# A change to a kernel

A Trainium2 kernel in raw Bass. Each change is traced through the code before it is run; then its result is given, and at the end why.

## The inputs

From the reference program:

~~~python
kernel_name = 'mk_flamingo_gated_d1_seqx_r4_9675d2'
~~~

The reference program's inputs, by name, type and shape:

~~~text
x: float32 [4, 1024, 256]
ctx_768: float32 [4, 64, 192]
mask_BxS2_bk0: bool [4, 64]
g_xattn: float32 [1]
g_ffn: float32 [1]
L0_xattn_ln_x_g: float32 [192]
L0_xattn_ln_x_b: float32 [192]
L0_xattn_ln_l_g: float32 [256]
L0_xattn_ln_l_b: float32 [256]
L0_xattn_qn_g: float32 [64]
L0_xattn_kn_g: float32 [64]
L0_xattn_Wq: float32 [256, 256]
L0_xattn_Wkv: float32 [512, 192]
L0_xattn_Wlkv: float32 [512, 256]
L0_xattn_Wo: float32 [256, 256]
L0_xattn_bo: float32 [256]
L0_ffn_w_router: float32 [256, 8]
L0_ffn_w1: float32 [8, 256, 1024]
L0_ffn_b1: float32 [8, 1024]
L0_ffn_w2: float32 [8, 1024, 256]
L0_ffn_b2: float32 [8, 256]
~~~

## The kernel

This version passes the check below. Parts that the changes do not touch are left out, as marked.

~~~python
from contextlib import ExitStack
import concourse.bass as bass
from concourse import mybir
F32 = mybir.dt.float32
F32R = mybir.dt.float32r
BF16 = mybir.dt.bfloat16
I32 = mybir.dt.int32
U8 = mybir.dt.uint8
ALU = mybir.AluOpType
ACT = mybir.ActivationFunctionType
AX = mybir.AxisListType.X
P = 128
def flamingo_gated_layer(nc, x, ctx_768, mask, g_xattn, g_ffn, ln_x_g, ln_x_b, ln_l_g, ln_l_b, qn_g, kn_g,
                         Wq, Wkv, Wlkv, Wo, bo, w_router, w1, b1, w2, b2, out):
    B, S, D = x.shape
# ... lines 16 to 18 left out
    NE = w_router.shape[1]
    HID = w1.shape[2]
    T = S // P
    NT = T + 1
    EC = D // P
    PAIRS = H // 2
    PC = 3 * P
    HALF = S // 2
    HT = T // 2
    KT = NT
    WINDOWS = PAIRS * B
    UNITS = 2 * KT
    GROUPS = UNITS // 2
    NG = WINDOWS * GROUPS
    TILES = WINDOWS * NT
    RING = 4
    LEAD = 7
    BLOCK = 32
    EPS, RMS_EPS = 1e-5, 1e-8
    SCALE = float(DH) ** -0.5
    SAFE = 60.0
    TM = 256
    MH = TM // P
    NTOK = B * S
    REGION = NTOK + TM
    ROW = D + 2
# ... lines 45 to 51 stand in the diff
        pad_at = persistent.enter_context(nc.sbuf_tensor("pad_at", [P, NE], I32))
        tile_count = persistent.enter_context(nc.sbuf_tensor("tile_count", [P, 1], I32))
        tile_row = persistent.enter_context(nc.sbuf_tensor("tile_row", [P, NTILES], I32))
        tile_switch = persistent.enter_context(nc.sbuf_tensor("tile_switch", [P, NTILES], I32))
        b1_raw = persistent.enter_context(nc.sbuf_tensor("b1_raw", [P, HC], F32))
        b2_raw = persistent.enter_context(nc.sbuf_tensor("b2_raw", [P, D], F32))
        ident = persistent.enter_context(nc.sbuf_tensor("ident", [P, P], F32))
        lnf = persistent.enter_context(nc.sbuf_tensor("lnf", [P, 2, HALF], F32))
        xr = persistent.enter_context(nc.sbuf_tensor("xr", [P, T, D], F32))
        xn = persistent.enter_context(nc.sbuf_tensor("xn", [P, T, D], F32))
        Q1 = persistent.enter_context(nc.sbuf_tensor("Q1", [P, H, S], F32R))
        K1 = persistent.enter_context(nc.sbuf_tensor("K1", [P, H, S + P], F32R))
        flat = lambda a: a[:].rearrange("p a b -> p (a b)")
        xrow = flat(lnf)[:, 0:MH * ROW].rearrange("p (m r) -> p m r", m=MH)
        x_loaded = persistent.enter_context(nc.semaphore("x_loaded"))
        w1_raw = flat(xr).rearrange("p (c h) -> p c h", c=EC)
        w2_raw = flat(xn).rearrange("p (c d) -> p c d", c=HC)
        w1_hi, w1_lo = (flat(Q1)[:, k * EC * HID:(k + 1) * EC * HID].rearrange("p (c h) -> p c h", c=EC) for k in range(2))
        w2_hi, w2_lo = (flat(K1)[:, k * HC * D:(k + 1) * HC * D].rearrange("p (c d) -> p c d", c=HC) for k in range(2))
        w1_parts = [tuple(w[:, :, k * HID // 2:(k + 1) * HID // 2] for w in (w1_raw, w1_hi, w1_lo)) for k in range(2)]
        w2_parts = [tuple(w[:, k * HC // 2:(k + 1) * HC // 2, :] for w in (w2_raw, w2_hi, w2_lo)) for k in range(2)]
        with ExitStack() as ctx:
            def sb(name, shape, dt=F32):
                return ctx.enter_context(nc.sbuf_tensor(name, shape, dt))
            def sem(name):
                return ctx.enter_context(nc.semaphore(name))
            w_hi = sb("w_hi", [P, EC, PAIRS * PC], F32R)
            w_lo = sb("w_lo", [P, EC, PAIRS * PC], F32R)
            wo = sb("wo", [P, EC, D])
# ... lines 81 to 96 left out
            bo_row = sb("bo_row", [P, D])
            tbo = sb("tbo", [P, D])
            shift = sb("shift", [P, 1])
            minus_half = sb("minus_half", [P, 16])
            iota_i = sb("iota_i", [P, 16], I32)
# ... lines 102 to 112 left out
            xb = sb("xb", [P, 2, T, D])
            ln_hi = sb("ln_hi", [P, EC, S], F32R)
            ln_lo = sb("ln_lo", [P, EC, S], F32R)
# ... lines 116 to 124 left out
            p_ring = sb("p_ring", [P, RING, S])
            o_sb = sb("o_sb", [P, 2, HALF])
            den = sb("den", [P, S])
            den_inv = sb("den_inv", [P, HALF // BLOCK])
            att = sb("att", [P, PAIRS, S])
            yT = sb("yT", [P, EC, S])
# ... lines 131 to 151 left out
            slot_i = sb("slot_i", [P, 2, T], I32)
            tiles_i = sb("tiles_i", [P, NE], I32)
            tiles = sb("tiles", [P, NE])
            ends = sb("ends", [P, NE])
            jump = sb("jump", [P, NE])
            tile_i = sb("tile_i", [P, NTILES], I32)
# ... lines 158 to 207 left out
            den_step = sem("den_step")
            den_ready = sem("den_ready")
            att_ready = sem("att_ready")
            o_done = sem("o_done")
            x2_stored = sem("x2_stored")
            st2_ready = sem("st2_ready")
            mv2_ready = sem("mv2_ready")
            var2_ready = sem("var2_ready")
            rstd2_ready = sem("rstd2_ready")
            y_ready = sem("y_ready")
            y2_ready = sem("y2_ready")
            yT_done = sem("yT_done")
            logits_done = sem("logits_done")
            route = sem("route")
            ez_ready = sem("ez_ready")
            chosen_ready = sem("chosen_ready")
            rank_done = sem("rank_done")
            base_ready = sem("base_ready")
# ... lines 226 to 232 stand in the diff
            first_cut = sem("first_cut")
            pads_known = sem("pads_known")
            rows_known = sem("rows_known")
            pads_filled = sem("pads_filled")
            passed = sem("passed")
            NCONST = 16
            NPOOL = 16
            ROUTE = 19
            CUTS = 6
            block = ctx.enter_context(nc.Block())
            def tile_at(g):
                c = g + LEAD
                return c if NT <= c < TILES else None
            def turned_at(g):
                c = g + LEAD - 1
                return c if NT <= c < TILES else None
            def mid_uses(w, i):
                b = w // 2
# ... lines 251 to 278 left out
                        yield g % 2, name
                for n, name in enumerate(tail_uses):
                    yield n % 2, name
            bank_of, before = {}, {}
            for k, name in bank_uses():
                bank_of[name] = k
                before[name] = sum(bank_of[other] == k for other in before)
            def bank(name):
                return psF[bank_of[name]]
            def wait_bank_free(pe, name):
                if before[name] > 0:
                    pe.wait_ge(bank_read[bank_of[name]], before[name])
            def wait_bank_read(eng, name):
                eng.wait_ge(bank_read[bank_of[name]], before[name] + 1)
            def load_sequence(sp, b):
                sp.dma_start(xr[:], x[b].rearrange("(t p) d -> p t d", p=P)).then_inc(seq_loaded, 16)
                sp.dma_start(cr[:], ctx_768[b]).then_inc(seq_loaded, 16)
                sp.dma_start(mask_u8[:], mask[b:b + 1].rearrange("a s -> s a")).then_inc(seq_loaded, 16)
# ... lines 297 to 303 stand in the diff
            def turned_heads(c):
                f, t = divmod(c, NT)
                n = P if t < T else SC
                ps = bank(("tile", c))
                return ps[:, 0:n], ps[:, P:P + n], f % 2, slice(t * P, t * P + n), t < T
            def norm_group(i):
                if i == 4:
                    return lnf[:, 0, 0:2 * SC].rearrange("p (c n) -> p c n", c=2), lc_hi[:, :, 0:SC], lc_lo[:, :, 0:SC]
                hb, c = divmod(i, EC)
                cols = slice(hb * HALF, (hb + 1) * HALF)
                return lnf[:, i % 2, :], ln_hi[:, c, cols], ln_lo[:, c, cols]
            def weight_groups():
                for c in range(EC):
                    for pair in range(PAIRS):
                        cols = slice(pair * PC, (pair + 1) * PC)
                        yield psS[c][:, pair, 0:PC], w_hi[:, c, cols], w_lo[:, c, cols]
                for c in range(2):
                    yield psO[c][:], wc_hi[:, c, :], wc_lo[:, c, :]
            @block.sync
            def _(sp):
                load_sequence(sp, 0)
                sp.dma_start(wst_q, Wq.rearrange("(b p) e -> p b e", p=P)).then_inc(weights_loaded, 16)
                sp.dma_start(wst_l, Wlkv.rearrange("(b p) e -> p b e", p=P)).then_inc(weights_loaded, 16)
                sp.dma_start(wst_c[:, :, 0:DC], Wkv.rearrange("(b p) e -> p b e", p=P)).then_inc(weights_loaded, 16)
                sp.dma_start(wst_o, Wo.rearrange("(b p) e -> p b e", p=P)).then_inc(weights_loaded, 16)
                sp.wait_ge(pool_const, 2)
                column = lambda v: v.rearrange("(d a) -> d a", a=1)
                wide = lambda v: v.rearrange("(a d) -> a d", a=1)
                for dst, src in (
                    (gl[:], ln_l_g.rearrange("(c p) -> p c", p=P)), (bl[:], ln_l_b.rearrange("(c p) -> p c", p=P)),
                    (gx[:, 0:1], column(ln_x_g[0:P])), (bx[:, 0:1], column(ln_x_b[0:P])),
                    (gx[0:DC - P, 1:2], column(ln_x_g[P:DC])), (bx[0:DC - P, 1:2], column(ln_x_b[P:DC])),
                    (qg[0:DH, :], column(qn_g)), (qg[DH:P, :], column(qn_g)),
                    (kg[0:DH, :], column(kn_g)), (kg[DH:P, :], column(kn_g)),
                    (qg_row[:], wide(qn_g).to_broadcast([P, DH])), (kg_row[:], wide(kn_g).to_broadcast([P, DH])),
                    (gate_raw[:, 0:1], wide(g_xattn).to_broadcast([P, 1])),
                    (gate_raw[:, 1:2], wide(g_ffn).to_broadcast([P, 1])),
                    (bo_row[:], wide(bo).to_broadcast([P, D])),
                    (router[:], w_router.rearrange("(c p) e -> p c e", p=P)),
                ):
# ... lines 344 to 352 stand in the diff
                    sp.wait_ge(mask_ready, b)
                    load_sequence(sp, b)
                    if b >= 2:
                        store_tokens(sp, b - 2)
                sp.wait_ge(xn_ready, B * 3)
                sp.wait_ge(xb_ready, B * 2)
                sp.dma_start(w1_raw, w1[0].rearrange("(c p) h -> p c h", p=P)).then_inc(raw_loaded, 16)
                sp.wait_ge(xT_done, B * 5)
                sp.dma_start(w2_raw, w2[0].rearrange("(c p) d -> p c d", p=P)).then_inc(raw_loaded, 16)
                store_tokens(sp, B - 2)
                store_tokens(sp, B - 1)
                sp.wait_ge(pads_known, 1)
                for e in range(NE):
                    at = sp.value_load(pad_at[0:1, e:e + 1], min_val=0, max_val=NE * REGION - TM)
                    sp.dma_start(routed[bass.ds(at, TM)].rearrange("(m p) r -> p m r", p=P), pad_rows[:]).then_inc(pads_filled, 16)
                sp.wait_ge(pads_filled, 16 * NE)
                sp.wait_ge(rows_known, 1)
                row = sp.value_load(tile_row[0:1, 0:1], min_val=0, max_val=NE * REGION - TM)
# ... lines 371 to 377 stand in the diff
                for a, value in ((gx, 0.0), (bx, 0.0), (ident, 0.0), (tri, 1.0), (ones, 1.0), (minus_half, -0.5), (pad_rows, 0.0),
                                 (var_in, 1.0), (base, 0.0)):
                    pool.memset(a[:], value).then_inc(pool_const, 1)
                pool.wait_ge(pool_const, 4)
                pool.affine_select(out=ident[:], in_=ident[:], compare_op=ALU.not_equal, fill=1.0, base=0,
                                   pattern=[[-1, P]], channel_multiplier=1).then_inc(ident_ready, 1)
                pool.affine_select(out=tri[:], in_=tri[:], compare_op=ALU.is_gt, fill=0.0, base=0,
                                   pattern=[[1, P]], channel_multiplier=-1).then_inc(ident_ready, 1)
                for a, value in ((wst_c[:, :, DC:2 * P], 0.0), (cn[:, DC:2 * P], 0.0), (lc_hi[:, :, SC:P], 0.0), (lc_lo[:, :, SC:P], 0.0),
                                 (K1[:, :, S + SC:S + P], 0.0), (V[:], 1.0)):
                    pool.memset(a if a.dtype == F32 else a.bitcast(F32), value).then_inc(pool_const, 1)
                pool.wait_ge(pool_const, NPOOL - 1)
                pool.memset(V[SC:P, T:2 * KT:KT, :], 0.0).then_inc(pool_const, 1)
                pool.wait_ge(pool_const, NPOOL)
                pool.iota(iota_i[:, 0:8], [[1, 8]], base=0, channel_multiplier=0).then_inc(iota_done, 1)
                pool.iota(iota_i[:, 8:16], [[P, 8]], base=0, channel_multiplier=1).then_inc(iota_done, 1)
                pool.iota(tile_i[:], [[1, NTILES]], base=0, channel_multiplier=0).then_inc(iota_done, 1)
                pool.engine_nop().then_inc(zero_ready, 1)
# ... lines 396 to 407 left out
                def residual(b, half):
                    if half == 0:
                        pool.wait_ge(seq_loaded, b * 48 + 48)
                        if b >= 2:
                            pool.wait_ge(x2_stored, (b - 1) * 16)
                            pool.wait_ge(y_ready, (b - 1) * T)
                    t = slice(half * HT, (half + 1) * HT)
                    pool.tensor_tensor(xb[:, b % 2, t, :], xr[:, t, :], tbo[:].unsqueeze(1).to_broadcast([P, HT, D]),
                                       ALU.add).then_inc(xb_ready, 1)
                def scatter(b, part):
# ... lines 418 to 420 left out
                    for t in range(part * 2, part * 2 + 2):
                        for k in range(2):
                            pool.indirect_dma_start(routed, bass.IndirectOffsetOnAxis(ap=slot_i[:, k, t:t + 1], axis=0),
                                                    rows[k][:, t, :], None,
                                                    bounds_check=NE * REGION - 1).then_inc(scattered, 16)
                def second_rows(b):
                    pool.wait_ge(y_ready, b * T + T)
                    pool.tensor_copy(rows[1][:, :, 0:D], rows[0][:, :, 0:D]).then_inc(y2_ready, 1)
# ... lines 429 to 459 left out
            def _(act):
# ... lines 461 to 561 left out
                act.activation(rows[1][:, :, 0:D], rows[0][:, :, 0:D], ACT.Copy).then_inc(y2_ready, 1)
                act.wait_ge(raw_loaded, 64)
                for raw, hi, _ in w1_parts + w2_parts:
                    act.activation(hi, raw, ACT.Copy).then_inc(first_hi_ready, 1)
            @block.vector
            def _(dve):
# ... lines 568 to 573 left out
                def norm_variance(b):
# ... lines 575 to 579 left out
                    dve.tensor_scalar(var_in[:, 0:T], mv[:, 0:T, 1], 1.0 + EPS, EPS * EPS, ALU.mult, ALU.add)
                    dve.tensor_scalar(var_in[0:SC, T:NT], mv[0:SC, T, 1:2], EPS, None, ALU.add).then_inc(var_ready, 1)
                def norm_rows(b, part):
                    if part == 0:
# ... lines 584 to 586 left out
                        dve.tensor_scalar(cn[:, 0:DC], cr[:], mv[0:SC, T, 0:1], rstd[0:SC, T:NT], ALU.subtract,
                                          ALU.mult).then_inc(xn_ready, 1)
                    for t in range(part * HT, part * HT + HT):
                        ins = dve.tensor_scalar(xn[:, t, :], xr[:, t, :], mv[:, t, 0:1], rstd[:, t:t + 1], ALU.subtract, ALU.mult)
                    ins.then_inc(xn_ready, 1)
                def mask_to_bias(b):
                    m = mask_bias[:, b % 2:b % 2 + 1]
                    dve.tensor_scalar(m, mask_u8[:], 3e38, -3e38, ALU.mult, ALU.add).then_inc(mask_cut, 1)
# ... lines 595 to 600 left out
                def mean_squares(c):
# ... lines 602 to 605 left out
                    dve.tensor_reduce(ss[0:p, c % 2, h], sq[0:p, c % 2, n].rearrange("p (h d) -> p h d", d=DH),
                                      AX, ALU.add).then_inc(ss_ready, 1)
                    dve.wait_ge(ss_ready, c + 1)
                    dve.tensor_scalar(ssm[0:p, c % 2, h], ss[0:p, c % 2, h], 1.0 / DH, RMS_EPS * RMS_EPS, ALU.mult,
                                      ALU.max).then_inc(ssm_ready, 1)
                def scale_heads(c):
# ... lines 612 to 616 left out
                    dve.tensor_tensor(
                        qkd[0:p, c % 2, n].rearrange("p (h d) -> p h d", d=DH),
                        bank(("tile", c))[0:p, n].rearrange("p (h d) -> p h d", d=DH),
                        rr[0:p, c % 2, h].unsqueeze(2).to_broadcast([p, heads, DH]), ALU.mult).then_inc(qkd_ready, 1)
                def heads_lo(c):
                    q_src, k_src, f, cols, with_q = turned_heads(c)
                    dve.wait_ge(qk_hi_ready, c + 1)
                    if with_q:
                        dve.scalar_tensor_tensor(out=q_lo[:, f, cols], in0=q_src, scalar=gqk[:, 0:1],
                                                 in1=q_hi[:, f, cols].bitcast(F32), op0=ALU.mult, op1=ALU.subtract)
# ... lines 627 to 633 left out
                def quotients(k, odd):
# ... lines 635 to 648 left out
                    dve.tensor_tensor(att[v, pair, n * HALF:(n + 1) * HALF], o_sb[v, odd, :], den[v, cols],
                                      ALU.mult).then_inc(att_ready, 1)
                def residual(b, q):
# ... lines 652 to 654 left out
                    for n in range(2):
                        xt = xb[:, b % 2, 2 * q + n, :]
                        ins = dve.scalar_tensor_tensor(out=xt, in0=bank(name)[:, n * D:(n + 1) * D], scalar=gate[:, 0:1], in1=xt,
                                                       op0=ALU.mult, op1=ALU.add)
                    ins.then_inc(bank_read[bank_of[name]], 1)
                def second_stats(b, q):
                    wait_bank_read(dve, ("out", b, q))
                    for t in (2 * q, 2 * q + 1):
                        dve.bn_stats(st2[:, t, :], xb[:, b % 2, t, :]).then_inc(st2_ready, 1)
                def second_variance(b):
# ... lines 665 to 669 left out
                    dve.tensor_scalar(var2[:], mv2[:, :, 1], EPS, None, ALU.add).then_inc(var2_ready, 1)
                def normed_rows(b, part):
                    if part == 0:
                        dve.wait_ge(rstd2_ready, b + 1)
                    for t in range(part * HT, part * HT + HT):
                        dve.tensor_scalar(rows[0][:, t, 0:D], xb[:, b % 2, t, :], mv2[:, t, 0:1], rstd2[:, t:t + 1], ALU.subtract,
                                          ALU.mult).then_inc(y_ready, 1)
# ... lines 677 to 693 left out
                def router_softmax(b):
                    then_step = stepper(b, 2)
                    dve.wait_ge(ez_ready, b + 1)
                    then_step(dve.tensor_reduce(psum_[:], pe_[:], AX, ALU.add))
                    then_step(dve.reciprocal(psum_[:], psum_[:]))
                    then_step(dve.tensor_tensor(prob[:], pe_[:], wide(psum_[:]), ALU.mult))
                def router_largest(b, k):
# ... lines 701 to 703 left out
                    then_step(dve.scalar_tensor_tensor(out=cand[:], in0=eq[:], scalar=-float(NE), in1=experts, op0=ALU.mult,
                                                       op1=ALU.add))
                    then_step(dve.tensor_reduce(pick[:, k, :], cand[:], AX, ALU.min))
                    then_step(dve.tensor_tensor(hot[:, k], cand[:], wide(pick[:, k, :]), ALU.is_equal))
                    if k == 0:
                        then_step(dve.scalar_tensor_tensor(out=prob2[:], in0=hot[:, 0], scalar=-2.0, in1=prob[:], op0=ALU.mult,
                                                           op1=ALU.add))
                def router_rows(b):
                    then_step = stepper(b, 16)
                    dve.tensor_tensor(chosen[:].rearrange("p (t e) -> p t e", t=T), hot[:, 0], hot[:, 1],
                                      ALU.add).then_inc(chosen_ready, 1)
                    for k in range(2):
                        dve.tensor_scalar(rows[k][:, :, D:D + 1].rearrange("p t a -> p (t a)"), token_id[:], 0.0, None, ALU.add)
                        ins = dve.tensor_scalar(rows[k][:, :, D + 1:D + 2].rearrange("p t a -> p (t a)"), top[:, k, :], gate[:, 1:2],
                                                None, ALU.mult)
                    then_step(ins)
                    dve.tensor_scalar(token_id[:], token_id[:], float(S), None, ALU.add)
                def router_slots(b):
# ... lines 722 to 724 left out
                    for t in range(T):
                        dve.tensor_tensor(base[:, t + 1, :], base[:, t, :], bank(name)[:, D + t * NE:D + (t + 1) * NE],
                                          ALU.add).then_inc(base_ready, 1)
                        dve.wait_ge(base_ready, b * (T + 2) + (t + 1))
                    dve.tensor_tensor(slot[:], bank(name)[:, 0:T * NE].rearrange("p (t e) -> p t e", t=T), base[:, 0:T, :],
                                      ALU.add).then_inc(bank_read[bank_of[name]], 1)
                    wait_bank_read(dve, name)
                    then_step(dve.tensor_tensor(slot[:], slot[:], region0[:].unsqueeze(1).to_broadcast([P, T, NE]), ALU.add))
                    then_step(dve.tensor_tensor(slot_hot[:], hot[:], slot[:].unsqueeze(1).to_broadcast([P, 2, T, NE]), ALU.mult))
                    dve.tensor_reduce(slot_f[:], slot_hot[:], AX, ALU.add).then_inc(base_ready, 1)
# ... lines 735 to 746 left out
                dve.tensor_scalar(region0[:], iota_i[:, 0:8], float(REGION), None, ALU.mult).then_inc(dve_const, 1)
                for n, (src, hi, lo) in enumerate(weight_groups()):
                    dve.wait_ge(w_hi_ready, n + 1)
                    dve.tensor_tensor(lo, src, hi.bitcast(F32), ALU.subtract).then_inc(w_ready, 1)
                norm_rows(0, 0)
                norm_rows(0, 1)
                dve.wait_ge(consts_loaded, 16 * NCONST)
                dve.tensor_tensor(qg_row[:], qg_row[:], kg_row[:], ALU.mult).then_inc(dve_const, 1)
                dve.scalar_tensor_tensor(out=gqk[:], in0=qg[:], scalar=SCALE, in1=kg[:], op0=ALU.mult,
                                         op1=ALU.mult).then_inc(dve_const, 1)
                dve.wait_ge(dve_const, 2)
                dve.tensor_reduce(shift[:], qg_row[:], AX, ALU.max, apply_absolute_value=True).then_inc(dve_const, 1)
                dve.wait_ge(gate_ready, 1)
                dve.tensor_scalar(tbo[:], bo_row[:], gate[:, 0:1], None, ALU.mult).then_inc(dve_const, 1)
                dve.wait_ge(dve_const, 4)
                dve.tensor_scalar(shift[:], shift[:], -SCALE * DH, SAFE, ALU.mult, ALU.add).then_inc(dve_const, 1)
                dve.wait_ge(dve_const, 6)
# ... lines 764 to 770 stand in the diff
                for i in range(5):
                    norm_lo(0, i)
                for c in range(NT + 1):
                    if c < NT:
                        mean_squares(c)
                    if c >= 1:
                        heads_lo(c - 1)
                    if c < NT:
                        scale_heads(c)
                for g in range(NG):
                    w, i = divmod(g, GROUPS)
                    b = w // 2
                    even, past, more = w % 2 == 0, b >= 1, b + 1 < B
                    if not even and past and i == 0:
                        router_logits(b - 1)
                    if not even and past and i == 1:
                        router_softmax(b - 1)
                    if not even and past and i == 5:
# ... lines 789 to 858 left out
                dve.tensor_tensor(pad_at[:], count, region0[:], ALU.add).then_inc(pads_known, 1)
                then_plan(dve.tensor_scalar(tiles_i[:], count, float(TM - 1), None, ALU.add))
                then_plan(dve.tensor_scalar(tiles_i[:], tiles_i[:], TM.bit_length() - 1, None, ALU.arith_shift_right))
                then_plan(dve.tensor_scalar(tiles[:], tiles_i[:], 1.0, None, ALU.max))
                dve.tensor_scalar(jump[:], tiles[:], -float(TM), float(REGION), ALU.mult, ALU.add)
                then_plan(dve.tensor_copy(ends[:, 0:1], tiles[:, 0:1]))
                for e in range(1, NE):
                    then_plan(dve.tensor_tensor(ends[:, e:e + 1], ends[:, e - 1:e], tiles[:, e:e + 1], ALU.add))
                then_plan(dve.tensor_tensor(begun[:], wide_e(tile_id[:]), wide_t(ends[:]), ALU.is_ge))
                then_plan(dve.tensor_tensor(jumped[:], begun[:], wide_t(jump[:]), ALU.mult))
                then_plan(dve.tensor_reduce(row_f[:], jumped[:], AX, ALU.add))
                then_plan(dve.scalar_tensor_tensor(out=row_f[:], in0=tile_id[:], scalar=float(TM), in1=row_f[:], op0=ALU.mult,
                                                   op1=ALU.add))
                dve.tensor_copy(tile_row[:], row_f[:]).then_inc(rows_known, 1)
                dve.tensor_reduce(expert_f[:], begun[:, :, 0:NE - 1], AX, ALU.add)
                then_plan(dve.tensor_scalar(tile_id[:], tile_id[:], 1.0, None, ALU.add))
                then_plan(dve.tensor_tensor(begun[:], wide_e(tile_id[:]), wide_t(ends[:]), ALU.is_equal))
                then_plan(dve.tensor_reduce(last_f[:], begun[:, :, 0:NE - 1], AX, ALU.add))
                dve.tensor_copy(tile_count[:], ends[:, NE - 1:NE])
                then_plan(dve.scalar_tensor_tensor(out=tile_switch[:], in0=expert_f[:], scalar=1.0, in1=last_f[:], op0=ALU.add,
                                                   op1=ALU.mult))
                for k, (raw, hi, lo) in enumerate(w1_parts + w2_parts):
                    dve.wait_ge(first_hi_ready, k + 1)
                    dve.tensor_tensor(lo, raw, hi.bitcast(F32), ALU.subtract).then_inc(first_cut, 1)
            @block.tensor
            def _(pe):
# ... lines 885 to 896 left out
                for c in range(EC):
                    for j in range(2):
                        turned.append((psF[1][:, c * D + j * P:c * D + (j + 1) * P], wst_o[:, j, c * P:(c + 1) * P], 6))
                for n, (dst, src, part) in enumerate(turned):
                    ins = pe.transpose(dst, src, ident[:])
                    if n + 1 == len(turned) or turned[n + 1][2] != part:
                        ins.then_inc(wT_done, 1)
                def passes(o, parts):
                    for n, (l, r) in enumerate(parts):
                        ins = pe.matmul(o, l, r, start=(n == 0), stop=(n == len(parts) - 1))
                    return ins
                def turn_norm(b, i):
                    name = ("norm", b, i)
                    wait_bank_free(pe, name)
                    if i < 4:
                        hb, c = divmod(i, EC)
                        pe.wait_ge(xn_ready, b * 3 + (hb + 2))
                        for t in range(HT):
                            ins = pe.transpose(bank(name)[:, t * P:(t + 1) * P], xn[:, hb * HT + t, c * P:(c + 1) * P], ident[:])
                    else:
                        pe.wait_ge(xn_ready, b * 3 + 1)
                        for c in range(2):
                            ins = pe.transpose(bank(name)[:, c * SC:(c + 1) * SC], cn[:, c * P:(c + 1) * P], ident[0:SC, 0:SC])
# ... lines 920 to 941 left out
                def turn_heads(c):
                    p, first = (P, 0) if c % NT < T else (SC, 1)
                    pe.wait_ge(qkd_ready, c + 1)
                    for j in range(first, 2):
                        ins = pe.transpose(bank(("tile", c))[:, j * P:j * P + p], qkd[0:p, c % 2, j * P:(j + 1) * P], ident[0:p, 0:p])
                    ins.then_inc(qkT_done, 1)
                def turn_rows(b, j):
# ... lines 949 to 952 left out
                    for t in range(HT):
                        ins = pe.transpose(bank(name)[:, t * P:(t + 1) * P], rows[0][:, hb * HT + t, c * P:(c + 1) * P], ident[:])
# ... lines 955 to 963 left out
                def ranks(b):
# ... lines 965 to 968 left out
                    pe.matmul(bank(name)[:, D:D + T * NE], ones[:], chosen[:], start=True, stop=True).then_inc(rank_done, 1)
                def project_out(b, q):
# ... lines 971 to 973 left out
                    for n in range(2):
                        t = 2 * q + n
                        ins = passes(bank(name)[:, n * D:(n + 1) * D], [(att[:, c, t * P:(t + 1) * P], wo[:, c, :]) for c in range(EC)])
# ... lines 977 to 1024 left out
                    w, i = divmod(g, GROUPS)
                    for u in (2 * g, 2 * g + 1):
                        scores(u)
                    if i != 5:
                        tile_steps(g)
                    if g >= 1:
                        values(2 * g - 2)
                    if i == 5:
                        tile_steps(g)
                    for name in mid_uses(w, i):
                        use(name)
                    if g >= 1:
                        values(2 * g - 1)
                    for name in late_uses(w, i):
                        use(name)
                values(2 * NG - 2)
                values(2 * NG - 1)
                for name in tail_uses:
# ... lines 1043 to 1050 stand in the diff
    TM = MH * P
    REGION = routed.shape[0] // NE
    NTOK = REGION - TM
    NQ = HC // 2
    tile_count, tile_row, tile_switch = plan
    b1_raw, b2_raw, w1_raw, w2_raw = raw
    w1_parts, w2_parts = parts
    (w1_hi, w1_lo), (w2_hi, w2_lo) = cut_weights
    NTILES = tile_row.shape[1]
    with ExitStack() as ctx:
        def sb(name, shape, dt=F32):
            return ctx.enter_context(nc.sbuf_tensor(name, shape, dt))
        def sem(name):
            return ctx.enter_context(nc.semaphore(name))
        b1_col = sb("b1_col", [P, HC])
        b2_row = sb("b2_row", [P, D])
        xT_hi = sb("xT_hi", [P, EC, TM], F32R)
        xT_lo = sb("xT_lo", [P, EC, TM], F32R)
        g32 = sb("g32", [P, 2, 2 * TM])
        g_hi = sb("g_hi", [P, HC, TM], F32R)
# ... lines 1071 to 1077 stand in the diff
        psX = ctx.enter_context(nc.psum_tensor("psX", [P, EC, TM], F32))
        psY = [ctx.enter_context(nc.psum_tensor(f"psY{i}", [P, 512], F32)) for i in range(MH)]
        xT_done = sem("xT_done2")
        meta_taken = sem("meta_taken")
        meta_moved = sem("meta_moved")
        xT_hi_ready = sem("xT_hi_ready")
        xT_ready = sem("xT_ready")
        raw_loaded = sem("raw_loaded2")
        w_hi_ready = sem("w_hi_ready2")
        w1_ready = sem("w1_ready")
        w2_ready = sem("w2_ready")
        w_cut = sem("w_cut")
        b1_taken = sem("b1_taken")
        h_done = sem("h_done")
        gelu_done = sem("gelu_done")
        g_hi_ready = sem("g_hi_ready")
        g_ready = sem("g_ready")
# ... lines 1095 to 1103 stand in the diff
            return eng.value_load(tile_switch[0:1, bass.ds(t, 1)], min_val=0, max_val=NE - 1)
        def count_of(eng):
            return eng.value_load(tile_count[0:1, 0:1], min_val=1, max_val=NTILES)
        block = ctx.enter_context(nc.Block())
        @block.sync
        def _(sp):
            def load(t):
                row = sp.value_load(tile_row[0:1, bass.ds(t, 1)], min_val=0, max_val=NE * REGION - TM)
                sp.wait_ge(xT_done, t + 1)
                sp.wait_ge(meta_taken, t + 1)
                sp.dma_start(xrow, routed[bass.ds(row, TM)].rearrange("(m p) r -> p m r", p=P)).then_inc(x_loaded, 16)
            tiles = count_of(sp)
            with sp.Fori(1, NTILES) as t, sp.If(t < tiles):
# ... lines 1117 to 1134 stand in the diff
            load_expert(1)
            tiles = count_of(pool)
            with pool.Fori(0, NTILES) as t, pool.If(t < tiles):
                expert = next_expert(pool, t)
# ... lines 1139 to 1148 stand in the diff
                        pool.sem_inc(passed, 1)
                        pool.wait_ge(w2_ready, t * 2 + 4)
                        pool.sem_inc(passed, 1)
                        pool.wait_ge(w_cut, expert + 1)
# ... lines 1153 to 1158 stand in the diff
            act.sem_inc(w_hi_ready, PARTS)
            def turned_hi(t):
                act.wait_ge(xT_done, t + 2)
                act.activation(xT_hi[:], psX[:], ACT.Copy).then_inc(xT_hi_ready, 1)
            act.activation(b1_col[:], b1_raw[:], ACT.Copy).then_inc(b1_taken, 1)
            turned_hi(0)
            act.wait_ge(b1_taken, 1)
            tiles = count_of(act)
            with act.Fori(0, NTILES) as t, act.If(t < tiles):
                for c in range(HC):
                    q = c // 2
                    if c % 2 == 0:
                        act.wait_ge(h_done, t * HC + (c + 2))
                        act.wait_ge(g_ready, t * NQ + (q - 1 + NQ))
                    act.activation(g32[:, q % 2, (c % 2) * TM:(c % 2 + 1) * TM], psH[q][:, (c % 2) * TM:(c % 2 + 1) * TM],
                                   ACT.Gelu_apprx_tanh, bias=b1_col[:, c:c + 1]).then_inc(gelu_done, 1)
                with act.If(t + 1 < tiles):
                    turned_hi(t + 1)
                expert = next_expert(act, t)
                with act.If(expert > 0):
                    act.wait_ge(raw_loaded, expert * 64)
                    for raw, hi, _ in w1_parts:
                        act.activation(hi, raw, ACT.Copy).then_inc(w_hi_ready, 1)
                    act.wait_ge(gelu_done, t * HC + 2 * HC)
                    act.sem_inc(passed, 1)
                    act.activation(b1_col[:], b1_raw[:], ACT.Copy).then_inc(b1_taken, 1)
                    act.wait_ge(y_done, t * MH + MH)
                    for raw, hi, _ in w2_parts:
# ... lines 1187 to 1195 stand in the diff
            dve.sem_inc(g_ready, NQ)
            dve.sem_inc(y_read, 1)
            def turned_lo(t):
                dve.wait_ge(xT_hi_ready, t + 1)
                dve.tensor_tensor(xT_lo[:], psX[:], xT_hi[:].bitcast(F32), ALU.subtract).then_inc(xT_ready, 1)
            def take_meta(t):
                dve.wait_ge(x_loaded, t * 16 + 16)
                dve.tensor_copy(meta_next[:], xrow[:, :, D:ROW]).then_inc(meta_taken, 1)
            def cut(parts, first, ready):
                for k, (raw, hi, lo) in enumerate(parts):
                    dve.wait_ge(w_hi_ready, first + (k + 1))
                    dve.tensor_tensor(lo, raw, hi.bitcast(F32), ALU.subtract).then_inc(ready, 1)
            def results(t):
                for m in range(MH):
# ... lines 1210 to 1226 stand in the diff
                for q in range(NQ):
                    dve.wait_ge(gelu_done, t * HC + (2 * q + 2 + HC))
                    g = g32[:, q % 2, :].rearrange("p (c n) -> p c n", c=2)
                    dve.tensor_copy(g_hi[:, 2 * q:2 * q + 2, :], g).then_inc(g_hi_ready, 1)
                    dve.wait_ge(g_hi_ready, t * NQ + (q + 1))
                    dve.tensor_tensor(g_lo[:, 2 * q:2 * q + 2, :], g, g_hi[:, 2 * q:2 * q + 2, :].bitcast(F32),
                                      ALU.subtract).then_inc(g_ready, 1)
                dve.wait_ge(meta_taken, t + 2)
                dve.tensor_copy(meta_now[:], meta_next[:]).then_inc(meta_moved, 1)
                dve.wait_ge(meta_moved, t + 1)
                dve.sem_inc(passed, 1)
# ... lines 1238 to 1243 stand in the diff
                    results(t)
                    dve.tensor_copy(b2_row[:], b2_raw[:]).then_inc(w_cut, 1)
                    cut(w2_parts, expert * PARTS + len(w1_parts), w2_ready)
                    dve.wait_ge(w_cut, expert + 1)
                    dve.sem_inc(passed, 1)
                with dve.Else():
                    dve.sem_inc(w1_ready, 2)
                    dve.sem_inc(w2_ready, 2)
                    results(t)
        @block.tensor
        def _(pe):
            pe.sem_inc(xT_done, 1)
            def turn(t):
                pe.wait_ge(x_loaded, t * 16 + 16)
                for c in range(EC):
                    for m in range(MH):
                        ins = pe.transpose(psX[:, c, m * P:(m + 1) * P], xrow[:, m, c * P:(c + 1) * P], ident[:])
                ins.then_inc(xT_done, 1)
            def first_layer(t):
                pe.wait_ge(xT_ready, t + 1)
                for c in range(HC):
# ... lines 1265 to 1269 left out
                    o = psH[q][:, (c % 2) * TM:(c % 2 + 1) * TM]
                    f = slice(c * P, (c + 1) * P)
                    parts = [p for k in range(EC) for p in ((w1_hi[:, k, f], xT_hi[:, k, :]), (w1_hi[:, k, f], xT_lo[:, k, :]),
                                                            (w1_lo[:, k, f], xT_hi[:, k, :]))]
                    for n, (l, r) in enumerate(parts):
                        ins = pe.matmul(o, l, r, start=(n == 0), stop=(n == len(parts) - 1))
                    ins.then_inc(h_done, 1)
            def second_layer(t):
                pe.wait_ge(y_read, t + 1)
                for q in range(NQ):
# ... lines 1280 to 1282 left out
                    for m in range(MH):
                        cols = slice(m * P, (m + 1) * P)
                        for c in (2 * q, 2 * q + 1):
                            for n, (l, r) in enumerate(((g_hi, w2_hi), (g_hi, w2_lo), (g_lo, w2_hi))):
                                ins = pe.matmul(psY[m][:, 0:D], l[:, c, cols], r[:, c, :], start=(c == 0 and n == 0),
# ... lines 1288 to 1291 left out
            tiles = count_of(pe)
            with pe.Fori(0, NTILES) as t, pe.If(t < tiles):
                first_layer(t)
                with pe.If(t + 1 < tiles):
# ... lines 1296 to 1300 left out
def kernel(**inputs):
# ... lines 1302 to 1306 left out
    for name in _INS:
        a = np.ascontiguousarray(inputs[name])
        arrays[f"in_{name}"] = a
        args.append(nc.dram_tensor(f"in_{name}", a.shape, mybir.dt.from_np(a.dtype), kind="ExternalInput").ap())
    shape = inputs["x"].shape
    out = nc.dram_tensor("out", shape, F32, kind="ExternalOutput").ap()
# ... lines 1313 to 1315 left out
~~~

## The check

Each version is built for the chip and then run in the instruction-level simulator with its race detector on. The run must end, and the outputs must be finite and agree with the reference within bounds. A version can fail by a data race, a semaphore race, a deadlock, NaN or inf, wrong values, a read of memory that it has not written, or a refusal by the build. The simulator fills memory that was never written with NaN and refuses most reads of bytes that still belong to an earlier tile.

## Change 1, to the kernel above

~~~diff
--- before.py
+++ after.py
@@ -45,7 +45,6 @@
     HC = HID // P
     NTILES = 2 * NTOK // TM + NE - 1
     routed = nc.dram_tensor("routed", (NE * REGION, ROW), F32).ap()
-    total = nc.dram_tensor("total", (NTOK + TM, D), F32).ap()
     persistent = ExitStack()
     with persistent, nc.allow_non_contiguous_dma(reason="columns of parameters, a few bytes each"):
         pad_rows = persistent.enter_context(nc.sbuf_tensor("pad_rows", [P, MH, ROW], F32))
@@ -226,7 +225,6 @@
             plan_ready = sem("plan_ready")
             slots_ready = sem("slots_ready")
             scattered = sem("scattered")
-            dump_zeroed = sem("dump_zeroed")
             zero_ready = sem("zero_ready")
             raw_loaded = sem("raw_loaded")
             first_hi_ready = sem("first_hi_ready")
@@ -297,7 +295,7 @@
             def store_tokens(sp, b):
                 for q in (2, 3):
                     wait_bank_read(sp, ("out", b, q))
-                sp.dma_start(total[b * S:(b + 1) * S].rearrange("(t p) d -> p t d", p=P), xb[:, b % 2]).then_inc(x2_stored, 16)
+                sp.dma_start(out[b].rearrange("(t p) d -> p t d", p=P), xb[:, b % 2]).then_inc(x2_stored, 16)
             def value_slots(c, p):
                 f, t = divmod(c, NT)
                 return V[0:p, (f % 2) * KT + t, :].rearrange("p (s d) -> p s d", s=3)[:, 0:3:2, :]
@@ -344,9 +342,6 @@
                     sp.dma_start(dst, src).then_inc(consts_loaded, 16)
                 sp.dma_start(b1_raw[:], b1[0].rearrange("(c p) -> p c", p=P)).then_inc(raw_loaded, 16)
                 sp.dma_start(b2_raw[:], b2[0:1].to_broadcast([P, D])).then_inc(raw_loaded, 16)
-                sp.wait_ge(zero_ready, 1)
-                sp.dma_start(total[NTOK:NTOK + TM].rearrange("(t p) d -> p t d", p=P),
-                             pad_rows[:, :, 0:D]).then_inc(dump_zeroed, 16)
                 for b in range(1, B):
                     sp.wait_ge(xn_ready, b * 3)
                     sp.wait_ge(xb_ready, b * 2)
@@ -371,7 +366,6 @@
                 sp.wait_ge(scattered, B * (32 * T))
                 sp.dma_start(xrow, routed[bass.ds(row, TM)].rearrange("(m p) r -> p m r", p=P)).then_inc(x_loaded, 16)
                 sp.wait_ge(x2_stored, 16 * B)
-                sp.wait_ge(dump_zeroed, 16)
                 sp.wait_ge(raw_loaded, 64)
             @block.gpsimd
             def _(pool):
@@ -764,7 +758,6 @@
                 dve.tensor_scalar(shift[:], shift[:], 0.0, None, ALU.min).then_inc(dve_const, 1)
                 dve.wait_ge(dve_const, 7)
                 dve.wait_ge(zero_ready, 1)
-                dve.wait_ge(dump_zeroed, 16)
                 dve.tensor_scalar(pad_rows[:, :, D:D + 1].rearrange("p m a -> p (m a)"), iota_i[:, 8:8 + MH],
                                   float(NTOK), None, ALU.add).then_inc(dve_const, 1)
                 mask_to_bias(0)
@@ -1043,8 +1036,8 @@
                     use(name)
         experts_phase(nc, (tile_count, tile_row, tile_switch), pad_rows, ident,
                       xrow, x_loaded, (b1_raw, b2_raw, w1_raw, w2_raw), ((w1_hi, w1_lo), (w2_hi, w2_lo)), (w1_parts, w2_parts),
-                      w1, b1, w2, b2, routed, total, out)
-def experts_phase(nc, plan, pad_rows, ident, xrow, x_loaded, raw, cut_weights, parts, w1, b1, w2, b2, routed, total, out):
+                      w1, b1, w2, b2, routed, out)
+def experts_phase(nc, plan, pad_rows, ident, xrow, x_loaded, raw, cut_weights, parts, w1, b1, w2, b2, routed, out):
     NE, D, HID = w1.shape
     EC, HC = D // P, HID // P
     MH, ROW = pad_rows.shape[1:]
@@ -1071,7 +1064,9 @@
         g_lo = sb("g_lo", [P, HC, TM], F32R)
         meta_next = sb("meta_next", [P, MH, 2])
         meta_now = sb("meta_now", [P, MH, 2])
-        token_i = sb("token_i", [P, MH], I32)
+        token_now = sb("token_now", [P, MH], I32)
+        token_next = sb("token_next", [P, MH], I32)
+        x_rows = sb("x_rows", [P, MH, D])
         y1 = sb("y1", [P, MH, D])
         y_out = sb("y_out", [P, MH, D])
         psH = [ctx.enter_context(nc.psum_tensor(f"psH{i}", [P, 2 * TM], F32)) for i in range(NQ)]
@@ -1095,9 +1090,11 @@
         y_done = sem("y_done")
         y_read = sem("y_read")
         y_ready = sem("y_ready2")
-        added = sem("added")
-        rows_free = sem("rows_free")
-        out_stored = sem("out_stored")
+        x_rows_zeroed = sem("x_rows_zeroed")
+        token_ready = sem("token_ready")
+        gathered = sem("gathered")
+        stored = sem("stored")
+        out_rows = out.rearrange("b s d -> (b s) d")
         passed = sem("passed2")
         PARTS = len(w1_parts) + len(w2_parts)
         def next_expert(eng, t):
@@ -1117,18 +1114,22 @@
                 load(t)
             sp.wait_ge(x_loaded, tiles * 16)
             sp.sem_inc(passed, 1)
-            sp.wait_ge(added, tiles * 32)
-            half = NTOK // 2
-            sp.dma_start(out.rearrange("b s d -> (b s) d")[0:half], total[0:half]).then_inc(out_stored, 16)
-            sp.wait_ge(out_stored, 32)
         @block.gpsimd
         def _(pool):
-            pool.sem_inc(rows_free, 1)
+            pool.memset(x_rows[:], 0.0).then_inc(x_rows_zeroed, 1)
+            def gather_rows():
+                for m in range(MH):
+                    pool.indirect_dma_start(x_rows[:, m, :], None, out_rows,
+                                            bass.IndirectOffsetOnAxis(ap=token_next[:, m:m + 1], axis=0),
+                                            bounds_check=NTOK - 1, oob_is_err=False).then_inc(gathered, 16)
             def load_expert(e):
                 pool.dma_start(w1_raw, w1[bass.ds(e, 1)].rearrange("a (c p) h -> p (a c) h", p=P)).then_inc(raw_loaded, 16)
                 pool.dma_start(w2_raw, w2[bass.ds(e, 1)].rearrange("a (c p) d -> p (a c) d", p=P)).then_inc(raw_loaded, 16)
                 pool.dma_start(b1_raw[:], b1[bass.ds(e, 1)].rearrange("a (c p) -> p (a c)", p=P)).then_inc(raw_loaded, 16)
                 pool.dma_start(b2_raw[:], b2[bass.ds(e, 1)].to_broadcast([P, D])).then_inc(raw_loaded, 16)
+            pool.wait_ge(x_rows_zeroed, 1)
+            pool.wait_ge(token_ready, 1)
+            gather_rows()
             pool.wait_ge(w_cut, 1)
             pool.wait_ge(b1_taken, 1)
             pool.wait_ge(x_loaded, 32)
@@ -1139,10 +1140,11 @@
                 pool.wait_ge(y_ready, t + 1)
                 pool.sem_inc(passed, 1)
                 for m in range(MH):
-                    pool.indirect_dma_start(total, bass.IndirectOffsetOnAxis(ap=token_i[:, m:m + 1], axis=0), y_out[:, m, :],
-                                            None, bounds_check=NTOK + TM - 1, compute_op=ALU.add).then_inc(added, 16)
-                pool.wait_ge(added, t * 32 + 32)
-                pool.sem_inc(rows_free, 1)
+                    pool.indirect_dma_start(out_rows, bass.IndirectOffsetOnAxis(ap=token_now[:, m:m + 1], axis=0), y_out[:, m, :],
+                                            None, bounds_check=NTOK - 1, oob_is_err=False).then_inc(stored, 16)
+                pool.wait_ge(stored, t * 32 + 32)
+                pool.sem_inc(passed, 1)
+                gather_rows()
                 with pool.If(expert > 0):
                     with pool.If(expert < NE - 1):
                         pool.wait_ge(w1_ready, t * 2 + 4)
@@ -1153,6 +1155,7 @@
                         pool.wait_ge(b1_taken, expert + 1)
                         pool.sem_inc(passed, 1)
                         load_expert(nc.s_assert_within(expert + 1, 0, NE - 1, skip_runtime_bounds_check_because="the If around it holds it"))
+            pool.wait_ge(gathered, tiles * 32 + 32)
         @block.scalar
         def _(act):
             act.sem_inc(gelu_done, HC)
@@ -1187,9 +1190,6 @@
                         act.activation(hi, raw, ACT.Copy).then_inc(w_hi_ready, 1)
                     act.wait_ge(b1_taken, expert + 1)
                     act.sem_inc(passed, 1)
-            act.wait_ge(added, tiles * 32)
-            half = NTOK // 2
-            act.dma_start(out.rearrange("b s d -> (b s) d")[half:NTOK], total[half:NTOK]).then_inc(out_stored, 16)
         @block.vector
         def _(dve):
             dve.sem_inc(meta_taken, 1)
@@ -1210,17 +1210,22 @@
                     dve.wait_ge(y_done, t * MH + (m + 1))
                     ins = dve.tensor_tensor(y1[:, m, :], psY[m][:, 0:D], b2_row[:], ALU.add)
                 ins.then_inc(y_read, 1)
-                dve.wait_ge(rows_free, t + 1)
-                dve.tensor_copy(token_i[:], meta_now[:, :, 0])
+                dve.wait_ge(gathered, t * 32 + 32)
+                dve.tensor_copy(token_now[:], meta_now[:, :, 0])
+                dve.tensor_copy(token_next[:], meta_next[:, :, 0])
                 dve.wait_ge(y_read, t + 2)
                 for m in range(MH):
-                    ins = dve.tensor_scalar(y_out[:, m, :], y1[:, m, :], meta_now[:, m, 1:2], None, ALU.mult)
+                    ins = dve.scalar_tensor_tensor(out=y_out[:, m, :], in0=y1[:, m, :], scalar=meta_now[:, m, 1:2],
+                                                   in1=x_rows[:, m, :], op0=ALU.mult, op1=ALU.add)
                 ins.then_inc(y_ready, 1)
             dve.sem_inc(w1_ready, 2)
             dve.sem_inc(w2_ready, 2)
             dve.tensor_copy(b2_row[:], b2_raw[:]).then_inc(w_cut, 1)
             turned_lo(0)
             take_meta(0)
+            dve.wait_ge(meta_taken, 2)
+            dve.tensor_copy(token_next[:], meta_next[:, :, 0]).then_inc(token_ready, 1)
+            dve.wait_ge(token_ready, 1)
             dve.wait_ge(w_cut, 1)
             tiles = count_of(dve)
             with dve.Fori(0, NTILES) as t, dve.If(t < tiles):
@@ -1238,6 +1243,8 @@
                 with dve.If(t + 1 < tiles):
                     turned_lo(t + 1)
                     take_meta(t + 1)
+                    dve.wait_ge(meta_taken, t + 3)
+                    dve.sem_inc(passed, 1)
                 expert = next_expert(dve, t)
                 with dve.If(expert > 0):
                     cut(w1_parts, expert * PARTS, w1_ready)
~~~

### Trace

**Step 1: the hunks in order.**
- `total` (DRAM) and `dump_zeroed` disappear, with one zeroing DMA and two waits.
- `store_tokens` writes `out[b]` instead of `total`, still on `x2_stored`.
- `experts_phase` loses `total`.
- `token_i` becomes `token_now` and `token_next`; `x_rows` [P, MH, D] is new.
- `added`, `rows_free` and `out_stored` go; `x_rows_zeroed`, `token_ready`, `gathered`, `stored` and the view `out_rows` come.
- SP and ACT lose their final copies to `out`.
- Pool gains a memset, `gather_rows`, a plain scatter in place of the accumulating one, and a final wait.
- DVE waits on `gathered`, copies two token tiles, and adds `x_rows` in a `scalar_tensor_tensor`. It also gains an early `token_next` copy and a `meta_taken` wait in the loop.

**Step 2: do the removed waits leave `pad_rows` open?**
The zeroing DMA read `pad_rows`, and DVE waited for that read before writing column D. With the reader gone, only the memset must come first. DVE keeps `dve.wait_ge(zero_ready, 1)`, and Pool raises `zero_ready` after `pool.wait_ge(pool_const, NPOOL)`, which counts the memset. The later padding DMA waits on `pads_known`, raised by a later instruction on DVE's FIFO queue. `dve_const` counts do not change. Nothing stays open.

**Step 3: is `out` written before the first gather?**
`store_tokens` runs for b = 0..B-1 and covers every token. SP ends its first block with `sp.wait_ge(x2_stored, 16 * B)`. The first gather is in the second `nc.Block()`, entered after the first block is left. The `token_ready` chain itself does not include `x2_stored`, so the order rests on the block's end. The reuse of first-phase SBUF by second-phase tensors rests on that boundary too. `out_rows` therefore holds attention output in all NTOK rows.

**Step 4: semaphore values on the first trip.**
`meta_taken` starts at 1 by `sem_inc`; `take_meta(0)` makes it 2. `dve.wait_ge(meta_taken, 2)` holds the read of `meta_next` until that copy lands. The copy into `token_next` raises `token_ready` to 1. Pool, after `x_rows_zeroed` 1 and `token_ready` 1, issues two gathers, so `gathered` goes to 32.
In trip t = 0, `meta_now` takes tile 0 and `meta_moved` reaches 1. `take_meta(1)` brings `meta_taken` to 3, and the wait is t + 3 = 3. `results(0)` waits `gathered` ≥ 32, writes `token_now` from tile 0 and `token_next` from tile 1, then `y_out`, and `y_ready` becomes 1. Pool waits 1, scatters (`stored` 32), waits 32, and gathers tile 1 (`gathered` 64).

**Step 5: a middle trip and the last.**
At t = 5: `gathered` has 32 + 5·32 = 192, and the wait is 5·32 + 32 = 192. Pool waits `stored` ≥ 192 after six trips of 32.
At t = tiles − 1 the `If(t + 1 < tiles)` is skipped, so `meta_next` still holds the last tile. `token_next` repeats those tokens, and the extra gather re-reads rows already stored. `gathered` ends at 32 + 32·tiles, exactly the final `pool.wait_ge(gathered, tiles * 32 + 32)`. No wait goes past its supply.

**Step 6: can two DMA groups fill one wait?**
The Trainium skill's DMA page warns that DMAs in flight on one semaphore can mix their partial counts. Here only the two gathers of one trip are in flight, and the wait asks for both full 16s. The next pair is issued after `y_ready` t + 1, which DVE raises after passing the `gathered` wait of trip t. `stored` is drained every trip. The counts cannot blend.

**Step 7: overwritten buffers.**
- `token_now`: DVE rewrites it in trip t after `gathered` ≥ 32t + 32, and those gathers were issued after `stored` ≥ 32t. The scatter that read it is finished.
- `token_next`: its gathers are the ones counted by the same wait.
- `x_rows`: gather t + 1 follows `y_ready` t + 1, raised by the last read on DVE. The m = 0 read precedes it in the FIFO.
- `y_out`: the scatter of t − 1 is covered by the same `stored` chain.
- `meta_next`: `results(t)` reads it before `take_meta(t + 2)` in DVE order, with DVE's own `g_hi_ready` waits of trip t + 1 between the two, and the new `t + 3` wait covers the read after write.
- `token_now` is read by Pool after `y_ready`, carried by a later DVE instruction than the copies, with a `y_read` wait between.
All of these hold.

**Step 8: do plain writes lose an expert's share?**
A token goes to two experts, so to two tiles. If gather t + 1 ran before scatter t landed, a share would vanish. `pool.wait_ge(stored, t * 32 + 32)` stands before `gather_rows()`, and a full completion count means the data has landed. The DMA page's rule that the queue alone does not order DMAs is thus respected. Within one tile all real tokens belong to one expert, since `ends` counts whole tiles per expert, and `hot` picks two different experts. The two scatters m = 0, 1 therefore name disjoint rows, with no repeated index.

**Step 9: padding rows.**
Their token column is NTOK + iota, that is NTOK to NTOK + TM − 1. Bounds are NTOK − 1 with `oob_is_err=False`, so they are to be skipped in both directions. All now exceed the bound, where they used to land in `total`'s dump. A skipped gather row keeps the zeros of the memset or an older finite row, so `x_rows` is never unwritten when DVE reads it. Whether a skipped row still counts toward the 16 is not shown here; the DMA page attaches the increments to each engine's last descriptor, not to a row. An expert with no tokens has a tile wholly of padding, which is the extreme case of this.

**Step 10: does the new order on Pool block anything?**
Before the loop Pool waits `token_ready`, which needs `turned_lo(0)` and `take_meta(0)`; these depend on `turn`, ACT and `x_loaded` 16, not on Pool. `load_expert(1)` then follows as before. Inside the loop `results(t)` needs the gather issued in trip t − 1, while weights for the tile come from earlier loads. No cycle forms. SP loses `added` and keeps `x_loaded`; ACT's tail needs nothing.

**Step 11: operands and space.**
`scalar_tensor_tensor` reads `y1`, `x_rows` and a [P, 1] scalar, all SBUF from partition 0, so the quadrant hazard on the VectorE page does not arise. fp32 to int32 copies were done for `token_i` already. The gather form has an SBUF destination and a DRAM source with an index tile, issued from Pool as the DMA page requires for indirect. `x_rows` adds 2 KiB per partition after the first phase's buffers are released.

**Step 12: values.**
Before: x2 plus two scaled shares by accumulation. Now: x2 gathered, the share multiplied by `meta_now[:, m, 1:2]` and added, then stored. The fp32 sum is the same in meaning, and every token is processed in its two tiles.

**Step 13: weighing.**
No fault was found. The riskiest access is the gather of tile t + 1 from `out_rows` after the scatter of tile t; `pool.wait_ge(stored, t * 32 + 32)` closes it. The remaining doubt is the handling of skipped out-of-range rows and the detector's view of indirect DMAs on `out`. The forecast is a pass.

Verdict before the run: it passes the check (chance of passing: 83 in 100).

### Result

The version passed the check. It also gave the right result on a Trainium2 chip.

## Why change 1 passed

A near version failed with a data race:

~~~text
RaceCondition: Single-core race (core 0)
READ(meta_next) without proper synchronization with prior op WRITE(meta_next) which is DVE instruction #980, but this READ is only synchronized with DVE instructions through #978.
Prior Instruction I-7014 : DVE TensorCopy wait:S[x_loaded]>=R[DVE_tmp_7011] out=[dt.float32@meta_next_set:[[4, 128], [1, 4]]] in=[dt.float32@lnf_set+256:[[1024, 128], [258, 2], [1, 2]]]  update:S[meta_taken]++1
Current Instruction I-7092 : DVE TensorCopy out=[dt.int32@token_next_set:[[2, 128], [1, 2]]] in=[dt.float32@meta_next_set:[[4, 128], [2, 2]]] 
~~~

From that version to this one:

~~~diff
--- before.py
+++ after.py
@@ -1244,4 +1244,6 @@
                     turned_lo(t + 1)
                     take_meta(t + 1)
+                    dve.wait_ge(meta_taken, t + 3)
+                    dve.sem_inc(passed, 1)
                 expert = next_expert(dve, t)
                 with dve.If(expert > 0):
~~~

The easiest place to break is DVE's new read of `meta_next`. In trip t, `take_meta(t + 1)` writes it with `tensor_copy(meta_next[:], xrow[:, :, D:ROW])`. Shortly afterwards `results(t)` reads it into `token_next`, so writer and reader share one engine. The rule is the VectorE page's: its DRAIN does not make a same-engine read-after-write safe, and a semaphore does.

`dve.wait_ge(meta_taken, t + 3)` is that semaphore. The initial `sem_inc` and `take_meta(0)` bring `meta_taken` to 2, and `take_meta(t + 1)` raises it to t + 3. On the last trip the `If` is skipped, and the earlier `dve.wait_ge(meta_taken, t + 2)` already covers the last write.

The near version lacks this wait. Its message names the pair: I-7014, DVE #980, writes `meta_next` and increments `meta_taken`; I-7092 reads it into `token_next`, synchronized only through #978. The waits in `results` on `y_done` and `gathered`, which stand before the read, did not order that pair.

The share sums also hold. `pool.wait_ge(stored, t * 32 + 32)` stands before `gather_rows()`, so a token's second expert reads the first one's stored row. The DMA page requires that completion wait, because sharing a queue or an engine does not make the earlier write land before the later read.

The trace in hindsight. The forecast was right. Step 4 set the new wait at t + 3 = 3 in trip 0, and step 7 closed the deciding access: "the new `t + 3` wait covers the read after write". The near run confirms that line is needed, though step 13 ranked the gather after the scatter as riskier. Step 1 miscounts the waits that go with `dump_zeroed` and the zeroing DMA: there are three, since SP's `sp.wait_ge(zero_ready, 1)` goes too. 

Step 8's two different experts and step 2's `dve_const` counts rest partly on left-out lines. Step 3 rests on block-end ordering. The result settles step 9's doubt for this input: the skipped padding rows left no wait short and no wrong value, in the simulator and on the chip. Dropping the `stored` wait was not run.

To carry over. When a VectorE change adds a read of a buffer that an earlier VectorE instruction writes, look between the two for a wait on the increment of that write or of a later VectorE compute instruction, or for an explicit drain; program order and the per-op DRAIN do not supply it.
